# A change to a kernel

A Trainium2 kernel in raw Bass. Each change is traced through the code before it is run; then its result is given, and at the end why.

## The kernel

This version passes the check below. Parts that the changes do not touch are left out, as marked.

~~~python
from contextlib import ExitStack
import concourse.bass as bass
from concourse import mybir
F32 = mybir.dt.float32
BF16 = mybir.dt.bfloat16
I32 = mybir.dt.int32
ALU = mybir.AluOpType
ACT = mybir.ActivationFunctionType
AX = mybir.AxisListType
EPS = 1e-5
Q_PART = (0, 1, 2, 0, 1, 0)
K_PART = (0, 0, 0, 1, 1, 2)
SLOTS = len(Q_PART)
def perceiver_block(nc, x, ctx, mask, w_q, w_k, w_v, w_o, a_wqT, a_wkT, a_wvT, w_exp, b_exp, w_up,
                    up_bias, w_down, w_conT, bias_cols, bias_rows, out, q_scratch, q_full):
    B, S, D = x.shape
    KEYS = ctx.shape[1]
    H, DK = 16, 8
    KT = KEYS // 128
    PAIRS = H // 2
    G = B * PAIRS
    STEPS = KT // 2
    CHUNKS = KEYS // 512
    HID = w_exp.shape[1]
    HB = HID // 128
    STAGES = w_up.shape[0]
    ROWS = 16 * SLOTS
    MROWS = 3
    assert S == 128 and D == 128 and STEPS == 8 and CHUNKS == 4 and HB == 4
    with ExitStack() as es:
        def sb(name, shape, dt=F32):
            return es.enter_context(nc.sbuf_tensor(name, shape, dt))
        def psum(name, shape):
            return es.enter_context(nc.psum_tensor(name, shape, F32))
        def sem(name):
            return es.enter_context(nc.semaphore(name))
        x_sb = sb("x_sb", [128, B, D])
        xo_sb = sb("xo_sb", [128, B, D])
        xn = sb("xn", [128, B, D])
        stats = sb("stats", [128, B, 6])
        moments = sb("moments", [128, B, 2])
        rstd = sb("rstd", [128, B])
        neg_half = sb("neg_half", [128, B])
        xnT = sb("xnT", [128, B * S])
# ... lines 45 to 48 left out
        parity = sb("parity", [128, 2])
        ident = sb("ident", [128, 128])
        identb = sb("identb", [128, 128], BF16)
# ... lines 52 to 60 left out
        kparts = sb("kparts", [128, 3, KEYS], BF16)
        krest = sb("krest", [128, 2, 512])
        kstack = sb("kstack", [128, 2, PAIRS, KEYS], BF16)
# ... lines 64 to 90 left out
        x2 = sb("x2", [128, B, D])
        x2b = sb("x2b", [128, B, D])
        f_xnT = sb("f_xnT", [128, B * S])
        f_h = probs
        stage_w = sb("stage_w", [128, 2, 2 * HID])
        up_y = sb("up_y", [128, 2, HID])
        row_y = sb("row_y", [1, 2, HID])
        down_y = sb("down_y", [128, 2, HID])
        bf_a, bf_b = qf, qrest
        ub_row = sb("ub_row", [1, HID])
        up_b = row_y[:, 0, :]
        up_bcol = sb("up_bcol", [128, HB])
        w_dn = xnT[:].rearrange("p (j d) -> p j d", j=HB)
        y_sb = xn
        mask_min = sb("mask_min", [128, B * CHUNKS])
        mask_low = sb("mask_low", [128, 1])
        flag_f = sb("flag_f", [1, 1])
        flag = sb("flag", [1, 1], I32)
# ... lines 109 to 112 left out
        g_q, g_qh, g_heads, g_negmax, g_sum = (g_mem[:, a:b] for a, b in (
            (14336, 14848), (14848, 14976), (14976, 14992), (14992, 14993), (14993, 14994)))
        ps_a = psum("ps_a", [128, 2, 512])
        ps_b = psum("ps_b", [128, 3, 512])
        ps_o = psum("ps_o", [128, 2, 512])
        ps_m = psum("ps_m", [128, 512])
        in_x, in_x1, in_wq, in_wk, in_wv, in_rows, in_tail = map(sem, ("in_x", "in_x1", "in_wq", "in_wk", "in_wv", "in_rows", "in_tail"))
        in_ctx = [sem(f"in_ctx{c}") for c in range(CHUNKS)]
        in_ffn = sem("in_ffn")
        in_stage = [sem("in_stage0"), sem("in_stage1")]
# ... lines 123 to 128 stand in the diff
        pool = sem("pool_chain")
        act = sem("act_chain")
        consts = sem("consts")
        var_ready, rstd_ready, xn_ready, xnT_ps, xnT_ready, q_ps, qpair_ready = map(
            sem, ("var_ready", "rstd_ready", "xn_ready", "xnT_ps", "xnT_ready", "q_ps", "qpair_ready"))
        ctxT_ps, ctxT_ready, k_ps, k1_ready, k2_ready, k3_ready, v_ps, v_ready = map(
            sem, ("ctxT_ps", "ctxT_ready", "k_ps", "k1_ready", "k2_ready", "k3_ready", "v_ps", "v_ready"))
        a_ps, a_max, b_ps, p_ready, pv_done = map(sem, ("a_ps", "a_max", "b_ps", "p_ready", "pv_done"))
        negmax_ready, mparts_ready, m_ps, m_ready = map(sem, ("negmax_ready", "mparts_ready", "m_ps", "m_ready"))
        oT_ready, o_ps, osum_ready, att_ready, o_clear = map(sem, ("oT_ready", "o_ps", "osum_ready", "att_ready", "o_clear"))
        tail_ps, tail_sb, t_var, t_rs, t_xn_ready, s_max_ready, row_sums = map(
            sem, ("tail_ps", "tail_sb", "t_var", "t_rs", "t_xn_ready", "s_max_ready", "row_sums"))
        up_ready, up_b_ready, down_ready, up_ps, up_bps, up_bcol_ready, gelu_ready, dn_tps, w_dn_ready, dn_ps, y_ready = map(
# ... lines 142 to 146 left out
        q_saved, g_in_q, g_in_mask, g_mask_read, g_k_ready, g_qh_ready, g_s_ps, g_max_ready, g_p_ready = map(
            sem, ("q_saved", "g_in_q", "g_in_mask", "g_mask_read", "g_k_ready", "g_qh_ready", "g_s_ps", "g_max_ready", "g_p_ready"))
        g_pT_ps, g_pT_ready, g_o_ps, g_o_read, g_dve = map(
            sem, ("g_pT_ps", "g_pT_ready", "g_o_ps", "g_o_read", "g_dve"))
        def chain_of(eng, s):
            n = [0]
            def link(ins, wait=True):
                n[0] += 1
                ins.then_inc(s, 1)
                if wait:
                    eng.wait_ge(s, n[0])
            return link
# ... lines 159 to 179 stand in the diff
                return {"turn": ctxT_ready, "k": k2_ready, "v": v_ready}[what], CHUNKS * b + c + 1
            return tail_sb, len(TAIL) * b + TAIL.index(what) + 1
        before = {}
        last = (v_ready, CHUNKS)
        for g_ in range(G):
# ... lines 185 to 188 left out
        for what_ in TAIL:
            before["tail", B - 1, what_, 0] = last
            last = read_of(("tail", B - 1, what_, 0))
        last = (y_ready, B)
        for b_ in range(B, 2 * B):
            for t_ in [("prep", b_) + t for t in PREP] + [("tail", b_, what_, 0) for what_ in TAIL]:
# ... lines 195 to 202 stand in the diff
            eng.wait_ge(flag_ready, 1)
            return eng.If(eng.value_load(flag[:], min_val=0, max_val=1) == 1)
        block = es.enter_context(nc.Block())
        @block.sync
        def _(sp):
            sp.dma_start(x_sb[:, 0, :], x[0]).then_inc(in_x, 16)
# ... lines 209 to 226 left out
            def load_k(b, p, slots=range(SLOTS)):
                for s in slots:
                    sp.dma_start(kstack[16 * s:16 * s + 16, b % 2, p, :],
                                 kparts[16 * p:16 * p + 16, K_PART[s], :]).then_inc(k_in[p], 16)
# ... lines 231 to 239 left out
            load_k(0, 0, range(0, 3))
            sp.wait_ge(k2_ready, CHUNKS)
            load_k(0, 0, range(3, 5))
            sp.wait_ge(k3_ready, CHUNKS)
            load_k(0, 0, range(5, 6))
# ... lines 245 to 257 stand in the diff
            for dst, src in ((wo_sb, w_o), (aq_sb, a_wqT), (ak_sb, a_wkT), (av_sb, a_wvT)):
                sp.dma_start(dst[:], src).then_inc(in_tail, 16)
            for b in range(1, B):
                if b + 1 < B:
                    for c in range(CHUNKS):
                        load_ctx(b + 1, c)
                sp.wait_ge(k3_ready, CHUNKS * (b + 1))
# ... lines 265 to 284 left out
        def _(gp):
            link = chain_of(gp, pool)
# ... lines 287 to 289 left out
            nc.gpsimd.tensor_copy(identb[:], ident[:]).then_inc(consts, 1)
            nc.gpsimd.memset(neg_half[:], -0.5).then_inc(consts, 1)
            nc.gpsimd.memset(ones_rows[:], 1.0019378662109375).then_inc(consts, 1)
            gp.wait_ge(consts, 3)
            for i, (b0, b1) in enumerate(PHASES):
                gp.wait_ge(var_ready, i + 1)
# ... lines 296 to 305 stand in the diff
                sl = slice(512 * c, 512 * c + 512)
                nc.gpsimd.tensor_tensor(kparts[:, 2, sl], krest[:, c % 2, :], kparts[:, 1, sl],
                                        ALU.subtract).then_inc(k3_ready, 1)
            def split_max(g):
                i = g % 2
                gp.wait_ge(negmax_ready, g + 1)
                if g >= 2:
                    gp.wait_ge(m_ps, g - 1)
                link(nc.gpsimd.tensor_copy(mparts[:, i, :, 0], negmax[:, i, :]))
                link(nc.gpsimd.tensor_tensor(mrest[:, i, :], negmax[:, i, :], mparts[:, i, :, 0], ALU.subtract))
                link(nc.gpsimd.tensor_copy(mparts[:, i, :, 1], mrest[:, i, :]))
                nc.gpsimd.tensor_tensor(mparts[:, i, :, 2], mrest[:, i, :], mparts[:, i, :, 1],
                                        ALU.subtract).then_inc(mparts_ready, 1)
            def load_stage(n):
                src = w_up[n] if n < STAGES else w_down[2 * STAGES - 1 - n]
                gp.dma_start(stage_w[:, n % 2, :], src.partition_broadcast(128)).then_inc(in_stage[n % 2], 16)
            def butterfly(n, y, parts):
                s = 2 ** (n if n < STAGES else 2 * STAGES - 1 - n)
                w = stage_w[0:parts, n % 2, :].rearrange("p (n s i j) -> p n i j s", s=s, i=2, j=2)
                yr = y[0:parts, n % 2, :].rearrange("p (n i s) -> p n i s", i=2, s=s)
                shape = [parts, HID // (2 * s), 2, s]
                first, second = (yr[:, :, e:e + 1, :].broadcast_to(shape) for e in range(2))
                w0, w1 = (w[:, :, :, e, :] if n < STAGES else w[:, :, e, :, :] for e in range(2))
                va, vb = (t[0:parts, :].rearrange("p (n i s) -> p n i s", i=2, s=s) for t in (bf_a, bf_b))
                link(nc.gpsimd.tensor_tensor(va, w0, first, ALU.mult), wait=False)
                link(nc.gpsimd.tensor_tensor(vb, w1, second, ALU.mult))
                link(nc.gpsimd.tensor_tensor(y[0:parts, (n + 1) % 2, :], bf_a[0:parts, :], bf_b[0:parts, :], ALU.add))
            def stage_part(i):
                n, row = divmod(i, 2) if i < 2 * STAGES else (i - STAGES, 0)
                if row:
                    butterfly(n, row_y, 1)
                else:
                    gp.wait_ge(in_stage[n % 2], 16 * (n // 2 + 1))
                    if n == 0:
                        gp.wait_ge(in_ffn, 64)
                        gp.wait_ge(qpair_ready, 4)
                        gp.wait_ge(q_saved, 16)
                    butterfly(n, up_y if n < STAGES else down_y, 128)
                if n == STAGES - 1 and row:
                    nc.gpsimd.tensor_tensor(up_b, row_y[:, STAGES % 2, :], ub_row[:], ALU.add).then_inc(up_b_ready, 1)
                if n + 2 < 2 * STAGES and (row or n >= STAGES):
                    load_stage(n + 2)
                if i == 3 * STAGES - 1:
                    gp.wait_ge(in_rows, 16)
                    nc.gpsimd.tensor_tensor(out_bias[:], rows[:, 2, :], rows[:, 3, :], ALU.add).then_inc(down_ready, 1)
# ... lines 351 to 371 stand in the diff
                for b in range(B, 2 * B):
                    power(2 * b)
                    power(2 * b + 1)
        @block.scalar
        def _(act_e):
            link = chain_of(act_e, act)
            def take(task, src):
                kind, b, what, c = task
                n = CHUNKS * b + c
                sl = slice(512 * c, 512 * c + 512)
                if what == "turn":
                    act_e.wait_ge(ctxT_ps, n + 1)
                    nc.scalar.copy(ctxT[:, sl], src).then_inc(ctxT_ready, 1)
                elif what == "k" and b >= B:
                    act_e.wait_ge(k_ps, n + 1)
                    nc.scalar.activation(g_kT[:, sl], src, ACT.Identity, bias=cols[:, 1:2]).then_inc(g_k_ready, 1)
# ... lines 388 to 394 stand in the diff
                    if b == 0:
# ... lines 396 to 402 stand in the diff
                    if b >= 2:
                        act_e.wait_ge(pv_done, STEPS * PAIRS * (b - 1))
                    nc.scalar.copy(vt[:, b % 2, 4 * c:4 * c + 4, :, 0:DK],
                                   src.rearrange("p (t h d) -> p t h d", t=4, h=H)).then_inc(v_ready, 1)
# ... lines 407 to 440 left out
            def load_mask(i):
                if i == 0:
                    act_e.wait_ge(q_out, 16)
                if i >= MRING:
                    act_e.wait_ge(mask_read, i - MRING + 1)
                act_e.dma_start(mask_sb[:, i % MRING, :], mask[i // CHUNKS, 0, :, 512 * (i % CHUNKS):512 * (i % CHUNKS) + 512]
                                ).then_inc(mask_in[i % MRING], 16)
            def take_xn(i):
                b0, b1 = PHASES[i]
                act_e.wait_ge(xnT_ps, i + 1)
# ... lines 451 to 462 stand in the diff
            place_max(0)
            for g in range(G):
                for k in range(STEPS):
                    exp_step(STEPS * g + k)
                    if k == 0 and 0 <= g - 4 < B * CHUNKS:
# ... lines 468 to 477 stand in the diff
                    take(("tail", b, what, 0), ps_m[:])
            def hidden(turn):
                act_e.wait_ge(up_bcol_ready, 1)
                for j in range(HB):
                    act_e.wait_ge(up_ps, HB * turn + j + 1)
                    src = ps_b[:, j, :] if j < 3 else ps_a[:, 0, :]
                    nc.scalar.activation(f_h[:, j, :], src, ACT.Gelu, bias=up_bcol[:, j:j + 1]).then_inc(gelu_ready, 1)
            tail(B - 1)
            hidden(0)
            with masked(act_e):
                act_e.wait_ge(y_out, 16 * B)
                for b in range(B):
                    for what, c in PREP:
                        take(("prep", B + b, what, c), ps_m[:])
                    with act_e.Fori(0, H) as h:
# ... lines 493 to 496 left out
                        for c in range(CHUNKS):
                            ins = nc.scalar.copy(g_pT[:, 512 * c:512 * c + 512], g_bank(c))
# ... lines 499 to 502 left out
        def _(ve):
# ... lines 504 to 528 left out
            def sum_outputs(g):
                ve.wait_ge(o_ps, g + 1)
                src = ps_o[:, g % 2, 128:256].rearrange("q (e h r) -> q h r e", e=2, h=2)[:, :, 0:DK + 1, :]
# ... lines 532 to 542 left out
            def take(task, src):
                kind, b, what, c = task
                if what == "k" and b < B:
                    split_k(b, c, src)
                    return
                if kind == "flag":
                    ve.wait_ge(low_ps, 1)
                    nc.vector.tensor_reduce(flag_f[:], src[0:1, 0:128], AX.X, ALU.min).then_inc(low_read, 1)
# ... lines 551 to 556 stand in the diff
                if what == "project":
                    nc.vector.tensor_tensor(x1[:], src[:, 0:D], xo_sb[:, b % B, :], ALU.add).then_inc(tail_sb, 1)
                    ve.wait_ge(tail_sb, len(TAIL) * b + TAIL.index(what) + 1)
                    link(nc.vector.tensor_tensor(x1v[:], x1[:], rows[:, 1, :], ALU.add), wait=False)
                    norm_stats(x1[:], t_stats[:], t_mom[:], t_var)
                elif what == "scores":
                    nc.vector.tensor_reduce(s_negmax[:], src[:, 0:S], AX.X, ALU.max, negate=True).then_inc(s_max_ready, 1)
                elif what == "self_out":
                    link(nc.vector.reciprocal(s_rsum[:], s_sum[:]))
                    nc.vector.scalar_tensor_tensor(out=x2[:, b % B, :], in0=src[:, 0:D], scalar=s_rsum[:], in1=x1v[:],
                                                   op0=ALU.mult, op1=ALU.add).then_inc(tail_sb, 1)
                    ve.wait_ge(tail_sb, len(TAIL) * b + TAIL.index(what) + 1)
                    norm_stats(x2[:, b % B, :], t_stats[:], t_mom[:], t_var)
            def tail_norm(b, second):
                ve.wait_ge(t_rs, 2 * b + second + 1)
                nc.vector.tensor_scalar(t_xn[:], x2[:, b % B, :] if second else x1[:], t_mom[:, 0:1], t_rstd[:],
                                        ALU.subtract, ALU.mult).then_inc(t_xn_ready, 1)
# ... lines 574 to 577 left out
            def split_q(i):
                b0, b1 = PHASES[i]
                sl = slice(S * b0, S * b1)
                ve.wait_ge(q_ps, i + 1)
                link(nc.vector.tensor_scalar(qf[:, sl], ps_o[:, 0, sl], cols[:, 0:1], float(DK) ** -0.5, ALU.add, ALU.mult))
                link(nc.vector.tensor_copy(qparts[:, 0, sl], qf[:, sl]))
                link(nc.vector.tensor_tensor(qrest[:, sl], qf[:, sl], qparts[:, 0, sl], ALU.subtract))
                link(nc.vector.tensor_copy(qparts[:, 1, sl], qrest[:, sl]))
                link(nc.vector.tensor_tensor(qparts[:, 2, sl], qrest[:, sl], qparts[:, 1, sl], ALU.subtract))
# ... lines 587 to 612 stand in the diff
            for ua in range(AHEAD * STEPS):
                chunk_max(ua)
                if ua == STEPS - 1:
                    row_max(0)
            for g in range(G):
                b, p = divmod(g, PAIRS)
                for k in range(STEPS):
# ... lines 620 to 625 left out
                    if (g, k) == (1, 2):
                        ve.wait_ge(in_rows, 16)
                        link(nc.vector.tensor_tensor(xo_sb[:], x_sb[:], rows[:, 0:1, :].broadcast_to([128, B, D]), ALU.add),
                             wait=False)
                    if k == 0 and b > 0 and p == 1:
# ... lines 631 to 643 stand in the diff
                for what in TAIL:
                    if what in ("turn_x1", "turn_x2"):
                        tail_norm(b, what == "turn_x2")
                    take(("tail", b, what, 0), ps_m[:])
            def result(turn):
                link(nc.vector.tensor_tensor(x2b[:], x2[:], out_bias[:].unsqueeze(1).broadcast_to([128, B, D]), ALU.add))
                for b in range(B):
                    ve.wait_ge(dn_ps, B * turn + b + 1)
                    src = (ps_a[:, 1, 0:D], ps_m[:, 0:D])[b % 2]
# ... lines 653 to 662 stand in the diff
                link(nc.vector.tensor_reduce(g_heads, ident[:].rearrange("p (h d) -> p h d", d=DK), AX.X, ALU.add))
                ve.wait_ge(g_in_q, 16)
                for b in range(B):
                    ve.wait_ge(g_in_mask, 16 * (b + 1))
                    nc.vector.tensor_scalar(g_drop, g_mask.bitcast(I32), 0.0, None, ALU.is_equal).then_inc(g_mask_read, 1)
                    ve.wait_ge(g_mask_read, b + 1)
# ... lines 669 to 692 left out
        def _(pe):
            def put(task, dst):
                kind, b, what, c = task
                n = CHUNKS * b + c
# ... lines 697 to 702 stand in the diff
                        ins = nc.tensor.transpose(dst[:, 128 * t:128 * t + 128], ctx_sb[:, 4 * c + t, :], ident[:])
                    ins.then_inc(ctxT_ps, 1)
                elif what == "k":
                    pe.wait_ge(ctxT_ready, n + 1)
                    pe.wait_ge(in_wk, 32)
                    nc.tensor.matmul(dst, wk_sb[:], ctxT[:, 512 * c:512 * c + 512], start=True, stop=True).then_inc(k_ps, 1)
                elif what == "v":
                    pe.wait_ge(ctxT_ready, n + 1)
                    pe.wait_ge(in_wv, 16)
                    for t in range(4):
                        key = 512 * c + 128 * t
                        ins = nc.tensor.matmul(dst[:, 128 * t:128 * t + 128], ctxT[:, key:key + 128], wv_sb[:],
                                               start=True, stop=True)
                    ins.then_inc(v_ps, 1)
                elif what == "turn_att":
                    pe.wait_ge(att_ready, b + 1)
                    nc.tensor.transpose(dst[:, 0:S], att[:], ident[:]).then_inc(tail_ps, 1)
                elif what == "project":
                    pe.wait_ge(in_tail, 64)
                    nc.tensor.matmul(dst[:, 0:D], attT[:], wo_sb[:], start=True, stop=True).then_inc(tail_ps, 1)
                elif what in ("turn_x1", "turn_x2"):
                    pe.wait_ge(t_xn_ready, 2 * b + 1 + (what == "turn_x2"))
                    nc.tensor.transpose(dst[:, 0:S], t_xn[:], ident[:]).then_inc(tail_ps, 1)
                elif what == "qkv":
                    nc.tensor.matmul(dst[:, 0:S], aq_sb[:], t_xnT[:], start=True, stop=True)
                    nc.tensor.matmul(dst[:, S:2 * S], ak_sb[:], t_xnT[:], start=True, stop=True)
                    nc.tensor.matmul(dst[:, 2 * S:2 * S + D], t_xnT[:], av_sb[:], start=True, stop=True).then_inc(tail_ps, 1)
                elif what == "scores":
                    nc.tensor.matmul(dst[:, 0:S], s_qT[:], s_kT[:], start=True, stop=True).then_inc(tail_ps, 1)
                elif what == "turn_p":
                    nc.tensor.transpose(dst[:, 0:S], s_p[:], ident[:]).then_inc(tail_ps, 1)
                elif what == "self_out":
                    nc.tensor.matmul(dst[:, 0:D], s_pT[:], s_v[:], start=True, stop=True).then_inc(tail_ps, 1)
            def put_misc(task):
                pe.wait_ge(*before[task])
                if task[0] == "tail" and task[2] != TAIL[0]:
                    pe.wait_ge(tail_sb, len(TAIL) * task[1] + TAIL.index(task[2]))
                put(task, ps_m[:])
            def scores_by_query(ua):
# ... lines 742 to 748 stand in the diff
                h, c = divmod(k, CHUNKS)
                nc.tensor.matmul(ps_a[:, ua % 2, :], qstack[0:ROWS, b, p, S * h:S * h + S],
                                 kstack[0:ROWS, b % 2, p, 512 * c:512 * c + 512], start=True, stop=True).then_inc(a_ps, 1)
            def scores_by_key(u):
# ... lines 753 to 760 left out
                for e in range(2):
                    key = 128 * (2 * k + e)
                    ins = nc.tensor.matmul(ps_b[:, u % 3, 256 * e:256 * e + 256],
# ... lines 764 to 790 left out
            def turn_max(g):
# ... lines 792 to 794 left out
                for h in range(2):
                    ins = nc.tensor.transpose(ps_o[ROWS:ROWS + MROWS, g % 2, 256 + 64 * h:320 + 64 * h].bitcast(BF16),
                                              mparts[:, g % 2, h, :], identb[:])
                ins.then_inc(m_ps, 1)
            def turn_xn(i):
                for b in range(*PHASES[i]):
                    pe.wait_ge(xn_ready, b + 1)
                    ins = nc.tensor.transpose(ps_m[:, S * b:S * b + S], xn[:, b, :], ident[:])
                ins.then_inc(xnT_ps, 1)
            def project_q(i):
                sl = slice(S * PHASES[i][0], S * PHASES[i][1])
# ... lines 806 to 824 stand in the diff
                if c == 3:
                    pe.wait_ge(v_ready, 1)
                put(("prep", 0, "v", c), V_BANK[c])
            pe.wait_ge(k2_ready, CHUNKS)
# ... lines 829 to 833 left out
            for g in range(G):
                for k in range(STEPS):
                    u = STEPS * g + k
                    scores_by_key(u)
                    if g + AHEAD < G:
# ... lines 839 to 845 stand in the diff
                    if misc_task(g, k):
                        put_misc(misc_task(g, k))
# ... lines 848 to 863 stand in the diff
            def feed_forward(turn):
                pe.wait_ge(tail_sb, len(TAIL) * B * (turn + 1))
                if turn == 0:
                    pe.wait_ge(p_ready, STEPS * G)
                for j in range(HB):
                    dst = ps_b[:, j, :] if j < 3 else ps_a[:, 0, :]
# ... lines 870 to 872 left out
                for b in range(B):
                    dst = (ps_a[:, 1, 0:D], ps_m[:, 0:D])[b % 2]
                    if b >= 2:
                        pe.wait_ge(y_ready, B * turn + b - 1)
                    for j in range(HB):
                        if b == 0:
                            pe.wait_ge(gelu_ready, HB * turn + j + 1)
                        ins = nc.tensor.matmul(dst, f_h[:, j, S * b:S * b + S], w_dn[:, j, :],
# ... lines 881 to 909 left out
def kernel(**inputs):
# ... lines 911 to 917 left out
    arrays = {
# ... lines 919 to 931 left out
    arrays = {n: np.ascontiguousarray(a) for n, a in arrays.items()}
    nc = bacc.Bacc("TRN2", target_bir_lowering=False, num_devices=1)
    aps = [nc.dram_tensor(f"in_{n}", a.shape, mybir.dt.from_np(a.dtype), kind="ExternalInput").ap() for n, a in arrays.items()]
    shape = arrays["x"].shape
    out = nc.dram_tensor("out_x", shape, F32, kind="ExternalOutput").ap()
    q_scratch = nc.dram_tensor("q_scratch", (128, 3, shape[0], 2 * shape[1]), BF16).ap()
    q_full = nc.dram_tensor("q_full", (128, shape[0] * shape[1]), F32).ap()
    perceiver_block(nc, *aps, out, q_scratch, q_full)
    got = run_bass_kernel_spmd(nc, [{f"in_{n}": a for n, a in arrays.items()}], core_ids=[0])
    return got.results[0]["out_x"]
~~~

## The check

Each version is built for the chip and then run in the instruction-level simulator with its race detector on. The run must end, and the outputs must be finite and agree with the reference within bounds. A version can fail by a data race, a semaphore race, a deadlock, NaN or inf, wrong values, a read of memory that it has not written, or a refusal by the build. The simulator fills memory that was never written with NaN and refuses most reads of bytes that still belong to an earlier tile.

## Change 1, to the kernel above

~~~diff
--- before.py
+++ after.py
@@ -123,6 +123,7 @@
         q_out0, q_out = sem("q_out0"), sem("q_out")
         q_in = [sem(f"q_in{b}") for b in range(B)]
         k_in = [sem(f"k_in{p}") for p in range(PAIRS)]
+        k_in_pool = [sem("k_in_pool0"), sem("k_in_pool1")]
         ones_in = sem("ones_in")
         y_out = sem("y_out")
         dve = sem("dve_chain")
@@ -159,21 +160,29 @@
         LAG = 2
         AHEAD = 2
         PREP = [(what, c) for c in range(CHUNKS) for what in ("turn", "k")] + [("v", c) for c in range(CHUNKS)]
+        PREP_AT = {0: ("turn", 0), 2: ("turn", 1), 4: ("v", 0), 6: ("v", 1), 8: ("turn", 2), 14: ("turn", 3),
+                   16: ("v", 2), 18: ("v", 3), 22: ("k", 0), 26: ("k", 1), 30: ("k", 2), 34: ("k", 3)}
         TAIL = ["turn_att", "project", "turn_x1", "qkv", "scores", "turn_p", "self_out", "turn_x2"]
-        TAIL_AT = {(1, 2): 0, (1, 6): 1, (2, 6): 2, (3, 2): 3, (3, 6): 4, (4, 2): 5, (4, 6): 6, (5, 6): 7}
+        TAIL_AT = dict(zip((10, 12, 20, 38, 41, 44, 46, 54), TAIL))
+        FFN_AT = {48: ("flag", 0, "low", 0), 50: ("ffn", 0, "bias", 0), 52: ("ffn", 0, "down", 0)}
         def misc_task(g, k):
             b, p = divmod(g, PAIRS)
-            if k in (0, 4) and b + 1 < B and 2 * p + k // 4 < len(PREP):
-                return ("prep", b + 1) + PREP[2 * p + k // 4]
-            if b > 0 and (p, k) in TAIL_AT:
-                return "tail", b - 1, TAIL[TAIL_AT[p, k]], 0
-            if (b, p, k) == (B - 1, 0, 2):
-                return "flag", 0, "low", 0
+            at = STEPS * p + k
+            if b + 1 < B and at in PREP_AT:
+                return ("prep", b + 1) + PREP_AT[at]
+            if b > 0 and at in TAIL_AT:
+                return "tail", b - 1, TAIL_AT[at], 0
+            if b == B - 1:
+                return FFN_AT.get(at)
             return None
+        def at(g, k, step):
+            return STEPS * (g % PAIRS) + k == step
         def read_of(task):
             kind, b, what, c = task
             if kind == "flag":
                 return low_read, 1
+            if kind == "ffn":
+                return (up_bcol_ready if what == "bias" else w_dn_ready), 1
             if kind == "prep":
                 if what == "k" and b >= B:
                     return g_k_ready, CHUNKS * (b - B) + c + 1
@@ -195,8 +204,13 @@
                 before[t_] = last
                 last = read_of(t_)
         PHASES = ((0, 1), (1, B))
+        WARM = 16
         K_BANK = (ps_a[:, 0, :], ps_a[:, 1, :], ps_o[:, 1, :], ps_b[:, 1, :])
         V_BANK = (ps_m[:], ps_b[:, 0, :], ps_b[:, 2, :], ps_m[:])
+        def k_loaded(b, p):
+            if p < PAIRS - 2:
+                return k_in[p], 16 * SLOTS * (b + 1)
+            return (k_in[p], 16 * SLOTS * b) if b else (k_in_pool[p - PAIRS + 2], 16 * SLOTS)
         def g_bank(c):
             return ps_a[:, c, :] if c < 2 else ps_b[:, c - 2, :]
         def masked(eng):
@@ -245,13 +259,12 @@
             load_k(0, 1)
             for c in range(CHUNKS):
                 load_ctx(1, c)
-            load_k(0, 2)
+            for p in range(2, PAIRS - 2):
+                load_k(0, p)
             sp.dma_start(rows[:].rearrange("p r d -> p (r d)"), bias_rows.partition_broadcast(128)).then_inc(in_rows, 16)
             sp.wait_ge(qpair_ready, 4)
             sp.dma_start(q_scratch[:, :, 1:B, :], qpair[:, :, 1:B, :, :].rearrange("p i b h s -> p i b (h s)")).then_inc(q_out, 16)
             sp.dma_start(q_full, qf[:]).then_inc(q_saved, 16)
-            for p in range(3, PAIRS):
-                load_k(0, p)
             sp.wait_ge(q_out, 16)
             for b in range(1, B):
                 load_q(b)
@@ -296,10 +309,6 @@
                 nc.gpsimd.tensor_tensor(rstd[:, b0:b1], moments[:, b0:b1, 1], neg_half[:, b0:b1],
                                         ALU.pow).then_inc(rstd_ready, 1)
             link(nc.gpsimd.memset(vt[:, :, :, :, DK:DK + 1], 1.0))
-            gp.dma_start(up_y[:, 0, :], w_exp).then_inc(in_ffn, 16)
-            gp.dma_start(down_y[:, STAGES % 2, :], w_conT).then_inc(in_ffn, 16)
-            gp.dma_start(row_y[:, 0, :], b_exp).then_inc(in_ffn, 16)
-            gp.dma_start(ub_row[:], up_bias).then_inc(in_ffn, 16)
             def split_third(b, c):
                 n = CHUNKS * b + c
                 gp.wait_ge(k2_ready, n + 1)
@@ -351,21 +360,35 @@
             def power(i):
                 gp.wait_ge(t_var, i + 1)
                 nc.gpsimd.tensor_tensor(t_rstd[:], t_mom[:, 1:2], neg_half[:, 0:1], ALU.pow).then_inc(t_rs, 1)
+            def load_k(p):
+                for s in range(SLOTS):
+                    gp.dma_start(kstack[16 * s:16 * s + 16, 0, p, :],
+                                 kparts[16 * p:16 * p + 16, K_PART[s], :]).then_inc(k_in_pool[p - PAIRS + 2], 16)
+            for c in range(CHUNKS):
+                split_third(0, c)
+            gp.wait_ge(k3_ready, CHUNKS)
+            load_k(PAIRS - 1)
+            split_max(0)
+            load_k(PAIRS - 2)
+            gp.dma_start(up_y[:, 0, :], w_exp).then_inc(in_ffn, 16)
+            gp.dma_start(down_y[:, STAGES % 2, :], w_conT).then_inc(in_ffn, 16)
+            gp.dma_start(row_y[:, 0, :], b_exp).then_inc(in_ffn, 16)
+            gp.dma_start(ub_row[:], up_bias).then_inc(in_ffn, 16)
             load_stage(0)
             load_stage(1)
-            for c in range(CHUNKS):
-                split_third(0, c)
-            split_max(0)
+            part = 0
             for g in range(G):
                 b, p = divmod(g, PAIRS)
                 if g + 1 < G:
                     split_max(g + 1)
-                if b > 0 and p in (2, 5):
-                    power(2 * (b - 1) + (p == 5))
-                if g < 3 * STAGES:
-                    stage_part(g)
-                if b + 1 < B and p < CHUNKS:
-                    split_third(b + 1, p)
+                if b > 0 and p in (2, 6):
+                    power(2 * (b - 1) + (p == 6))
+                if b + 1 < B and p in (3, 4):
+                    split_third(b + 1, 2 * (p - 3))
+                    split_third(b + 1, 2 * (p - 3) + 1)
+                elif g >= 1 and part < 3 * STAGES:
+                    stage_part(part)
+                    part += 1
             power(2 * (B - 1))
             power(2 * (B - 1) + 1)
             with masked(gp):
@@ -388,7 +411,7 @@
                 elif what == "v" and b >= B:
                     act_e.wait_ge(v_ps, n + 1)
                     nc.scalar.copy(g_v[:, sl], src).then_inc(v_ready, 1)
-                elif kind == "flag":
+                elif kind in ("flag", "ffn"):
                     return
                 elif what == "k":
                     act_e.wait_ge(k_ps, n + 1)
@@ -396,7 +419,7 @@
                         act_e.wait_ge(in_wk, 32)
                     elif c == 0:
                         for p in range(PAIRS):
-                            act_e.wait_ge(k_in[p], 16 * SLOTS * b)
+                            act_e.wait_ge(*k_loaded(b - 1, p))
                     nc.scalar.activation(kparts[:, 0, sl], src, ACT.Identity, bias=cols[:, 1:2]).then_inc(k1_ready, 1)
                 elif what == "v":
                     act_e.wait_ge(v_ps, n + 1)
@@ -451,12 +474,13 @@
                 nc.scalar.copy(xnT[:, S * b0:S * b1], ps_m[:, S * b0:S * b1]).then_inc(xnT_ready, 1)
             take(("prep", 0, "turn", 0), ps_b[:, 0, :])
             take_xn(0)
+            take(("prep", 0, "turn", 1), ps_b[:, 1, :])
             for c in range(CHUNKS):
+                if c + 2 < CHUNKS:
+                    take(("prep", 0, "turn", c + 2), ps_b[:, (c + 2) % 3, :])
                 take(("prep", 0, "k", c), K_BANK[c])
-                if c == 0:
+                if c == 2:
                     take_xn(1)
-                if c + 1 < CHUNKS:
-                    take(("prep", 0, "turn", c + 1), ps_b[:, (c + 1) % 3, :])
             link(nc.scalar.mul(abq_s[:], cols[:, 3:4], float(D) ** -0.5))
             for c in range(CHUNKS):
                 take(("prep", 0, "v", c), V_BANK[c])
@@ -468,10 +492,11 @@
                         load_mask(g - 4)
                     if k == 2 and g >= 1:
                         take_outputs(g - 1)
-                    if k == 5 and g + 1 < G:
+                    if k == 6 and g + 1 < G:
                         place_max(g + 1)
-                    if k % 2 == 1 and misc_task(g, k - 1):
-                        take(misc_task(g, k - 1), ps_m[:])
+                    g_, k_ = divmod(STEPS * g + k - 1, STEPS)
+                    if g_ >= 0 and misc_task(g_, k_):
+                        take(misc_task(g_, k_), ps_m[:])
             take_outputs(G - 1)
             def tail(b):
                 for what in TAIL:
@@ -551,6 +576,14 @@
                     ve.wait_ge(low_read, 1)
                     nc.vector.tensor_scalar(flag[:], flag_f[:], 0.0, None, ALU.is_equal).then_inc(flag_ready, 1)
                     return
+                if kind == "ffn":
+                    if what == "bias":
+                        ve.wait_ge(up_bps, 1)
+                        nc.vector.tensor_copy(up_bcol[:], src[:, 0:HB]).then_inc(up_bcol_ready, 1)
+                    else:
+                        ve.wait_ge(dn_tps, 1)
+                        nc.vector.tensor_copy(xnT[:], src).then_inc(w_dn_ready, 1)
+                    return
                 if kind == "prep" or what not in ("project", "scores", "self_out"):
                     return
                 ve.wait_ge(tail_ps, len(TAIL) * b + TAIL.index(what) + 1)
@@ -587,26 +620,32 @@
                 for j in range(2):
                     nc.vector.tensor_scalar(qpair[:, :, b0:b1, j, :], qparts[:, :, sl].rearrange("p i (b s) -> p i b s", s=S),
                                             parity[:, j:j + 1], None, ALU.mult).then_inc(qpair_ready, 1)
-            for i, (b0, b1) in enumerate(PHASES):
+            def norm_x(i):
+                b0, b1 = PHASES[i]
+                ve.wait_ge(rstd_ready, i + 1)
+                for b in range(b0, b1):
+                    nc.vector.tensor_scalar(xn[:, b, :], x_sb[:, b, :], moments[:, b, 0:1], rstd[:, b:b + 1],
+                                            ALU.subtract, ALU.mult).then_inc(xn_ready, 1)
+            def stats_x(i):
+                b0, b1 = PHASES[i]
                 ve.wait_ge((in_x, in_x1)[i], 16)
                 for b in range(b0, b1):
                     link(nc.vector.bn_stats(stats[:, b, :], x_sb[:, b, :]), wait=(b == b1 - 1))
                 for b in range(b0, b1):
                     link(nc.vector.bn_aggr(moments[:, b, :], stats[:, b, :]), wait=(b == b1 - 1))
                 nc.vector.tensor_scalar_add(moments[:, b0:b1, 1], moments[:, b0:b1, 1], EPS).then_inc(var_ready, 1)
-                if i == 0:
-                    ve.wait_ge(consts, 1)
-                    link(nc.vector.tensor_reduce(parity[:], ident[:].rearrange("p (a j d) -> p j a d", j=2, d=DK),
-                                                 AX.XY, ALU.add), wait=False)
-                ve.wait_ge(rstd_ready, i + 1)
-                for b in range(b0, b1):
-                    nc.vector.tensor_scalar(xn[:, b, :], x_sb[:, b, :], moments[:, b, 0:1], rstd[:, b:b + 1],
-                                            ALU.subtract, ALU.mult).then_inc(xn_ready, 1)
-                if i == 0:
-                    ve.wait_ge(in_wk, 32)
-                    split_q(0)
+            stats_x(0)
+            ve.wait_ge(consts, 1)
+            link(nc.vector.tensor_reduce(parity[:], ident[:].rearrange("p (a j d) -> p j a d", j=2, d=DK), AX.XY, ALU.add),
+                 wait=False)
+            norm_x(0)
+            stats_x(1)
+            ve.wait_ge(in_wk, 32)
+            split_q(0)
             for c in range(CHUNKS):
                 split_k(0, c, K_BANK[c])
+                if c == 0:
+                    norm_x(1)
             split_q(1)
             for i in range(2):
                 nc.vector.memset(ps_o[:, i, 0:S], 0.0).then_inc(o_clear, 1)
@@ -631,13 +670,16 @@
                         normalise(b - 1)
                     if k == 3 and 0 <= g - 5 < B * CHUNKS:
                         search_mask(g - 5)
-                    if (b, p, k) == (B - 1, 0, 0):
+                    if b == B - 1 and at(g, k, 46):
                         ve.wait_ge(mask_read, B * CHUNKS)
                         nc.vector.tensor_reduce(mask_low[:], mask_min[:], AX.X, ALU.min).then_inc(low_ready, 1)
-                    if b > 0 and (p, k) in ((2, 5), (5, 5)):
-                        tail_norm(b - 1, p == 5)
-                    if k % 2 == 1 and misc_task(g, k - 1):
-                        take(misc_task(g, k - 1), ps_m[:])
+                    if b > 0 and (at(g, k, 19) or at(g, k, 51)):
+                        tail_norm(b - 1, at(g, k, 51))
+                    for late in (1, 2):
+                        g_, k_ = divmod(STEPS * g + k - late, STEPS)
+                        task = misc_task(g_, k_) if g_ >= 0 else None
+                        if task and (task[2] == "k") == (late == 2):
+                            take(task, ps_m[:])
             sum_outputs(G - 1)
             normalise(B - 1)
             def tail(b):
@@ -653,10 +695,6 @@
                     nc.vector.tensor_tensor(y_sb[:, b, :], src, x2b[:, b, :], ALU.add).then_inc(y_ready, 1)
             tail(B - 1)
             ve.wait_ge(down_ready, 1)
-            ve.wait_ge(up_bps, 1)
-            nc.vector.tensor_copy(up_bcol[:], ps_o[:, 0, 0:HB]).then_inc(up_bcol_ready, 1)
-            ve.wait_ge(dn_tps, 1)
-            nc.vector.tensor_copy(xnT[:], ps_o[:, 1, :]).then_inc(w_dn_ready, 1)
             result(0)
             with masked(ve):
                 ve.wait_ge(y_out, 16 * B)
@@ -697,6 +735,17 @@
                 if kind == "flag":
                     pe.wait_ge(low_ready, 1)
                     nc.tensor.transpose(dst[0:1, 0:128], mask_low[:], ident[:]).then_inc(low_ps, 1)
+                elif what == "bias":
+                    pe.wait_ge(up_b_ready, 1)
+                    for j in range(HB):
+                        ins = nc.tensor.matmul(dst[:, j:j + 1], up_b[:, 128 * j:128 * j + 128], ident[0:1, 0:1],
+                                               start=True, stop=True)
+                    ins.then_inc(up_bps, 1)
+                elif what == "down":
+                    pe.wait_ge(down_ready, 1)
+                    for j in range(HB):
+                        ins = nc.tensor.transpose(dst[:, 128 * j:128 * j + 128], down_y[:, 0, 128 * j:128 * j + 128], ident[:])
+                    ins.then_inc(dn_tps, 1)
                 elif what == "turn":
                     pe.wait_ge(in_ctx[c], 16 * (b + 1))
                     for t in range(4):
@@ -742,7 +791,7 @@
                 g, k = divmod(ua, STEPS)
                 b, p = divmod(g, PAIRS)
                 if k == 0:
-                    pe.wait_ge(k_in[p], 16 * SLOTS * (b + 1))
+                    pe.wait_ge(*k_loaded(b, p))
                     pe.wait_ge(q_in[b], 16 * SLOTS)
                 if ua >= 2:
                     pe.wait_ge(a_max, ua - 1)
@@ -806,19 +855,22 @@
                 pe.wait_ge(xnT_ready, i + 1)
                 nc.tensor.matmul(ps_o[:, 0, sl], wq_sb[:], xnT[:, sl], start=True, stop=True).then_inc(q_ps, 1)
             pe.wait_ge(consts, 1)
+            for i in range(WARM):
+                nc.tensor.transpose(ps_a[:, 0, 0:64].bitcast(BF16), identb[:], identb[:])
             put(("prep", 0, "turn", 0), ps_b[:, 0, :])
             turn_xn(0)
+            put(("prep", 0, "turn", 1), ps_b[:, 1, :])
             pe.wait_ge(in_wq, 16)
             project_q(0)
             put(("prep", 0, "k", 0), K_BANK[0])
+            put(("prep", 0, "turn", 2), ps_b[:, 2, :])
+            put(("prep", 0, "k", 1), K_BANK[1])
+            pe.wait_ge(ctxT_ready, 1)
+            put(("prep", 0, "turn", 3), ps_b[:, 0, :])
+            put(("prep", 0, "k", 2), K_BANK[2])
             turn_xn(1)
-            for c in range(1, CHUNKS):
-                if c == 3:
-                    pe.wait_ge(ctxT_ready, 1)
-                put(("prep", 0, "turn", c), ps_b[:, c % 3, :])
-                if c == 1:
-                    project_q(1)
-                put(("prep", 0, "k", c), K_BANK[c])
+            put(("prep", 0, "k", 3), K_BANK[3])
+            project_q(1)
             for c in range(CHUNKS):
                 if c == 1:
                     pe.wait_ge(ctxT_ready, CHUNKS)
@@ -839,7 +891,7 @@
                         scores_by_query(STEPS * (g + AHEAD) + k)
                     if u >= LAG:
                         outputs(u - LAG)
-                    if k == 4 and g + 1 < G:
+                    if k == 5 and g + 1 < G:
                         turn_max(g + 1)
                     if k == 6 and g >= 1:
                         turn_outputs(g - 1)
@@ -848,16 +900,6 @@
             for u in range(STEPS * G - LAG, STEPS * G):
                 outputs(u)
             turn_outputs(G - 1)
-            pe.wait_ge(up_b_ready, 1)
-            pe.wait_ge(osum_ready, G)
-            for j in range(HB):
-                ins = nc.tensor.matmul(ps_o[:, 0, j:j + 1], up_b[:, 128 * j:128 * j + 128], ident[0:1, 0:1],
-                                       start=True, stop=True)
-            ins.then_inc(up_bps, 1)
-            pe.wait_ge(down_ready, 1)
-            for j in range(HB):
-                ins = nc.tensor.transpose(ps_o[:, 1, 128 * j:128 * j + 128], down_y[:, 0, 128 * j:128 * j + 128], ident[:])
-            ins.then_inc(dn_tps, 1)
             def tail(b):
                 for what in TAIL:
                     put_misc(("tail", b, what, 0))
~~~

### Trace

1. The diff, hunk by hunk.
 - New semaphores `k_in_pool[0..1]`.
 - `misc_task` becomes a table over step 8p+k; a new kind "ffn" is added; `read_of` covers it.
 - `WARM` and `k_loaded` are added.
 - Sync drops `load_k(0, p)` for p = 6, 7 and issues the others earlier.
 - Pool: FFN loads move later; Pool loads kstack pairs 7 and 6; the stage parts get a counter `part`; `split_third` goes two at a time to p = 3, 4; `power` moves from p = 5 to p = 6.
 - ACT: new order of turn/k/take_xn; `place_max` at k = 6; misc reads one step later.
 - DVE: `norm_x`/`stats_x` are split; "k" is read two steps late; "bias" and "down" are read from `ps_m`.
 - PE: warm-up into `ps_a` bank 0, new prologue order, `turn_max` at k = 5, and the final up-bias and down transposes become misc tasks.

2. Shapes. `HB == 4` gives HID = 512. The old copy `tensor_copy(xnT[:], ps_o[:, 1, :])` is 512 wide, and xnT is `[128, B * S]` with S = 128, so B = 4. With H = 16, PAIRS = 8 and G = 32.

3. Warm-up. PE waits `consts` 1. The first Pool increment of consts is the `identb` copy, so identb is written by then. The output `ps_a[:, 0, 0:64].bitcast(BF16)` is 128 bf16 columns, the operand form that `turn_max` uses. The next write there is k 0 with `start=True`, on the same PE; the Trainium skill (PSUM) says PE writes land in issue order. Closed.

4. Prologue banks. turn 0, 1, 2 use ps_b 0, 1, 2. turn 3 reuses bank 0 after `pe.wait_ge(ctxT_ready, 1)`. k 3 writes ps_b 1 after ctxT_ready 4, which covers the read of turn 1. `turn_xn(1)` writes ps_m after `project_q(0)` waited xnT_ready 1. v 0 writes ps_m after `project_q(1)` waited xnT_ready 2.
 Can `project_q(1)` write ps_o bank 0 while DVE reads phase 0 there? xnT_ready 2 needs `xn_ready` 4, from `norm_x(1)`, which DVE issues after the linked reads of `split_q(0)`. Closed.

5. Prologue progress. ACT order: turn 0, xn 0, turn 1, turn 2, k 0, turn 3, k 1, k 2, xn 1, k 3. PE puts turn 2 after k 0, which needs ctxT_ready 1, and after `project_q(0)`, which needs xnT_ready 1; ACT gives both before its turn 2. `turn_xn(1)` needs DVE past `split_k(0, 0)`, fed by ACT k 0. Pool's second rstd needs var_ready 2, from `stats_x(1)`, which precedes `split_k`. No cycle.

6. kstack loads. Pool waits `k3_ready` 4 before `load_k(7)`; each third waited k2_ready. Each pair gets 6 DMAs of 16 = 96 on its own semaphore, and `k_loaded(0, 6)` waits 96 there. For b = 1, p = 6 the wait is k_in[6] at 96, as Sync has issued only one batch on it. ACT's reuse of kparts for b = 1 waits `k_loaded(0, p)` for all eight pairs. Closed, with full counts awaited.

7. Misc slots. Prep steps 0..34, tail steps 10, 12, 20, 38, 41, 44, 46, 54 and FFN steps 48, 50, 52 do not collide. The first v of batch b+1 at step 4 follows turn 0 at step 0; v 2 at 16 follows turn 2 at 8; k 3 is at 34. The new odd step 41 is read at 42, since the parity test is gone. k at 22 is read by ACT at 23 and DVE at 24; k at 34 by DVE at 36, before the next task at 38. The lines that fill `before` in the loop over `g_` are left out.

8. Tail timing. project at 12 gives t_var at DVE step 13; Pool's `power` at p = 2 serves `tail_norm` at 19; PE turns at 20. self_out at 46 is read at 47; `power` at p = 6 serves `tail_norm` at 51. In Pool's p = 3, chunks 0 and 1 need k2 from DVE steps 24 and 28, and `split_max` for p = 4 stands ahead of them, so `turn_max` at step 29 is served. krest: DVE's chunk 2 at 32 needs third 0 done, which it is at Pool p = 3. Closed.

9. `place_max(g + 1)` at ACT k = 6 now falls in the step of PE's `turn_outputs(g - 1)`, and both touch ps_o bank (g+1)%2. Before, ACT at k = 5 was not held ahead of PE at k = 6 by `outputs(u - LAG)` either, which reaches only the probabilities of k = 4. The waits inside `turn_outputs` are left out; nothing printed decides this.

10. FFN readers. DVE copies up_bcol from `src[:, 0:HB]` after up_bps 1, and xnT from ps_m after dn_tps 1; the earlier xnT readers (`project_q`) are long past. The bias matmul waits `up_b_ready`. The removed `osum_ready` wait protected ps_o, which the moved work no longer touches. The remaining question is whether `down_ready` comes: PE waits on it at step 52 of the last batch, g = 30, k = 4.

11. Count of the stage parts. `down_ready` is incremented only when `i == 3 * STAGES - 1`. The old loop ran `if g < 3 * STAGES: stage_part(g)`, with 32 slots. The new one is `elif g >= 1 and part < 3 * STAGES`, skipped where `b + 1 < B and p in (3, 4)`.
 Batch 0: p = 1, 2, 5, 6, 7, five parts (0..4). Batch 1: p = 0, 1, 2, 5, 6, 7, six (5..10). Batch 2: six (11..16). Batch 3: eight (17..24). The total is 25, the last being part 24 at g = 31. No later line calls `stage_part`.

12. Size of STAGES. `STAGES = w_up.shape[0]` is not printed as a number. A butterfly over HID = 512 pairs elements at distance `s = 2 ** n`, with `HID // (2 * s)` groups; a full one ends at s = 256 with one group, n = 8, so STAGES = 9. The generic `down_y[:, STAGES % 2, :]` is needed for an odd count, which agrees. Then 3 × 9 = 27 parts are needed, the last being i = 26, and only 0..24 run. With 8 or fewer stages 24 parts would fit, the last at g = 30. The full butterfly is the natural reading.

13. Consequence with 27. `up_b_ready` comes from i = 17 in batch 3 at p = 0, so "bias" at step 50 is served. "down" at step 52 executes `pe.wait_ge(down_ready, 1)`. No increment remains: Pool leaves its loop after part 24 and goes on to `power(6)`, waiting t_var 7 from the last batch's tail, which PE has not computed. PE stays at g = 30, ACT and DVE then wait on the scores. That is a hang on every schedule.

14. Weighing. Prologue, loads and tail close by the printed waits; the `place_max` bank question rests on lines not shown. The shortage of two stage slots is certain if STAGES is 9 and is met before any output is written. Forecast: a deadlock at PE's wait for `down_ready`, with the unprinted stage count as the doubt.

Verdict before the run: it deadlocks (chance of passing: 36 in 100).

### Result

The version deadlocked.

~~~text
DeadlockException: Deadlock detected!
simulate(): machine quiescent with 39 timeline(s) still parked — deadlock:
  core 0 I-2054: parked on SemWait { wait: SyncWait { sync_type: semaphore, id: 153, ant_name: Some("b_ps"), wait_mode: sem_ge_imm, wait_value: Some(246), wait_reg: None }, receive_overhead_ns: 4 }
  core 0 I-328: parked on SemWait { wait: SyncWait { sync_type: semaphore, id: 182, ant_name: Some("y_ready"), wait_mode: sem_ge_imm, wait_value: Some(1), wait_reg: None }, receive_overhead_ns: 0 }
  core 0 I-3292: parked on SemWait { wait: SyncWait { sync_type: semaphore, id: 179, ant_name: Some("dn_tps"), wait_mode: sem_ge_imm, wait_value: Some(1), wait_reg: None }, receive_overhead_ns: 7 }
  core 0 I-6937: parked on SemWait { wait: SyncWait { sync_type: semaphore, id: 174, ant_name: Some("down_ready"), wait_mode: sem_ge_imm, wait_value: Some(1), wait_reg: None }, receive_overhead_ns: 29 }
[cut]
~~~

## Trying a fix

Steps 11 to 13 found this fault: `elif g >= 1 and part < 3 * STAGES:` supplies too few turns. The message's `down_ready` wait for 1 is PE's, `dn_tps` 1 is DVE's behind it, and `b_ps` 246 is the next score of g = 30. The rest is cut.

~~~diff
--- before.py
+++ after.py
@@ -387,5 +387,5 @@
                     split_third(b + 1, 2 * (p - 3))
                     split_third(b + 1, 2 * (p - 3) + 1)
-                elif g >= 1 and part < 3 * STAGES:
+                if g >= 1 and part < 3 * STAGES:
                     stage_part(part)
                     part += 1
~~~

Every group from g = 1 now runs one part, so part 26 falls at g = 27, before PE's wait at g = 30, and part 17 at g = 18. The added parts wait only on Pool's own chain and finished loads, so no new cycle appears. Pool carries more work at p = 3 and 4. A fault hidden so far, such as the moved `place_max` or the end of the kernel, is the remaining doubt. Chance of passing: 80 in 100.

The patched version passed the check.

The pass confirms the shortage of turns, in the simulator and not on a chip. The patch cures it and gives up part of the change: in batches 0 to 2, Pool's groups p = 3 and 4 run a stage part besides two thirds. By the count, two extra turns in the last batch alone should also do; no run tested that. The forecast's "finished loads" is too strong: `in_stage` waits for loads that Pool has issued, perhaps not finished. "The rest is cut" is not exact either: the message also prints a wait for `y_ready` 1, which DVE raises only in `result`, and it does not get that far. No run tested other hunks alone.

## Why change 1 failed

The rule is the code's own: a wait whose increment is never issued cannot pass. Before the change, `if g < 3 * STAGES` gave every group from g = 0 a part, so all 27 had run by g = 26, and PE waited only after the group loop. A chip would be harmed too: the Trainium skill (debugging hangs) names unsatisfiable semaphore waits as a cause of hangs.

The trace in hindsight. The forecast was right. Step 11 decided it, with "The total is 25", and step 13 named the parked wait. One clause of step 13 is false: "ACT and DVE then wait on the scores" holds for ACT only, since DVE parks at step 53 in `ve.wait_ge(dn_tps, 1)`. The verdict does not rest on it. Step 12 rested on a guess, "The full butterfly is the natural reading". The result settles it: a hang needs more than 25 parts, hence at least nine stages, and `HID // (2 * s)` groups with HID = 512 allow no more than nine. Step 7 left `before` open and step 9 left the `place_max` bank open, both over left-out lines. The patched version leaves both places alone and passed the check; that speaks for the simulator only.

To carry over. When a change restricts the loop turns that advance a work counter, count the turns left against the parts required, and check that the part carrying the only increment still runs and that nothing it needs stands behind the wait on it.
